# A change to a kernel

A Trainium2 kernel in Tile for eight cores. Each change is traced through the code before it is run; then its result is given, and at the end why.

## The inputs

From the reference program:

~~~python
kernel_name = 'mk_conv_seq_d1_conv_nhwc768_1b4fcf'
_drawn_inputs = setup_float32
def setup_float32(seed: int = 0):
    np.random.seed(seed)
    _w = jnp.asarray
    def _rec_inputs():
        import jax
        import jax.numpy as jnp
        _gk = jax.random.key(0)
        x = -4.65e-05 + 0.9999 * jax.random.normal(jax.random.fold_in(_gk, 1), (4, 128, 128, 768), jnp.float32)
        return x
    x = _rec_inputs()
    def _L0_conv_setup():
        import jax, jax.numpy as jnp
        import numpy as np
        HIDDEN = 768
        NUM_BLOCKS = 8
        BLOCK = HIDDEN // NUM_BLOCKS
        FACTOR = 1
        LAMBDA = 0.01
        SCALE = 0.02
        def _softshrink(v, lam):
            return jnp.sign(v) * jnp.maximum(jnp.abs(v) - lam, 0.0)
        key = jax.random.key(0)
        k0, k1, k2, k3, k4 = jax.random.split(key, 5)
        B, H, W, C = (4, 128, 128, HIDDEN)
        x = jax.random.normal(k0, (B, H, W, C), dtype=jnp.float32)
        w1 = SCALE * jax.random.normal(k1, (2, NUM_BLOCKS, BLOCK, BLOCK * FACTOR), dtype=jnp.float32)
        b1 = SCALE * jax.random.normal(k2, (2, NUM_BLOCKS, BLOCK * FACTOR), dtype=jnp.float32)
        w2 = SCALE * jax.random.normal(k3, (2, NUM_BLOCKS, BLOCK * FACTOR, BLOCK), dtype=jnp.float32)
        b2 = SCALE * jax.random.normal(k4, (2, NUM_BLOCKS, BLOCK), dtype=jnp.float32)
        return {'x': x, 'w1': w1, 'b1': b1, 'w2': w2, 'b2': b2}
    _L0_conv_all = _L0_conv_setup()
    _L0_conv_in = {k: v for k, v in _L0_conv_all.items() if k in ('w1', 'b1', 'w2', 'b2', )}
    del _L0_conv_all
    return {
        "x": x,
        "L0_conv_w1": _L0_conv_in["w1"],
        "L0_conv_b1": _L0_conv_in["b1"],
        "L0_conv_w2": _L0_conv_in["w2"],
        "L0_conv_b2": _L0_conv_in["b2"],
    }
def setup_float32(seed=0):
    import zlib
    import numpy as np
    out = dict(_drawn_inputs(seed))
    spreads = {}
    factors = {'L0_conv_b1': 8.0}
    for name, (base, spread) in spreads.items():
        noise = np.random.default_rng([zlib.crc32(name.encode()), seed]).standard_normal(out[name].shape)
        drawn = base * np.exp(spread * noise) if base else spread * noise
        out[name] = jnp.asarray(drawn.astype(out[name].dtype))
    for name, factor in factors.items():
        out[name] = (out[name] * factor).astype(out[name].dtype)
    return out
def setup_inputs():
    return {k: jnp.asarray(v).astype(jnp.bfloat16) for k, v in setup_float32(0).items()}
~~~

## The kernel

This version passes the check below.

~~~python
import numpy as np
import ml_dtypes
import concourse.bass as bass
from concourse import mybir
from concourse.replica_groups import get_cc_xor_peer_info
BF = mybir.dt.bfloat16
F32 = mybir.dt.float32
ALU = mybir.AluOpType
ACTF = mybir.ActivationFunctionType
POOL = mybir.EngineType.Pool
SP = mybir.EngineType.SP
PE = mybir.EngineType.PE
ACT = mybir.EngineType.Activation
DVE = mybir.EngineType.DVE
N = 128
C = 96
CH = 768
LAM = 0.01
NB = 4
def input_shard_spec():
    blk = ("core_a", "core_b", "hbm")
    return {
        "x": (None, None, None, blk),
        "L0_conv_w1": (None, blk, None, None),
        "L0_conv_b1": (None, blk, None),
        "L0_conv_w2": (None, blk, None, None),
        "L0_conv_b2": (None, blk, None),
    }
def _tables():
    th = 2 * np.pi / N
    s = 1 / np.sqrt(N)
    k = np.arange(N)
    kw = np.arange(65)
    ho = np.arange(1, 64)
    a = th * np.outer(k, kw)
    fwe = np.stack([np.cos(a), -np.sin(a)], -1).reshape(N, 130) * s
    fwo = np.stack([-np.sin(a), -np.cos(a)], -1).reshape(N, 130) * s
    rc = np.concatenate([np.cos(th * np.outer(kw, k)), np.sin(th * np.outer(ho, k))], 0) * s
    rc[0] *= 0.5
    rc[64] *= 0.5
    r5 = np.concatenate([np.cos(th * np.outer(k, kw)), np.sin(th * np.outer(k, ho))], 1) * s
    a2 = th * np.outer(np.arange(64), k)
    sg = (-1.0) ** k
    fe = np.stack([2 * np.cos(a2), -2 * np.sin(a2)], 1) * s
    fo = np.stack([2 * np.sin(a2), 2 * np.cos(a2)], 1) * s
    fe[0, 0], fe[0, 1] = s, sg * s
    fo[0, 0], fo[0, 1] = -sg * s, s
    eye = np.eye(N)
    flip = eye[(-k) % N]
    parts = {
        "fwe": fwe, "fwo": fwo, "rc": rc, "r5": r5,
        "fe": fe.reshape(N, N), "fo": fo.reshape(N, N),
        "me": (eye + flip) / 2, "md": (eye - flip) / 2, "mdn": -(eye - flip) / 2,
        "ih": eye / 2, "ihn": -eye / 2,
    }
    offs, o = {}, 0
    for n, v in parts.items():
        offs[n] = (o, o + v.shape[1])
        o += v.shape[1]
    return np.concatenate(list(parts.values()), 1).astype(ml_dtypes.bfloat16), offs
def kernel(tc, ins, outs):
    nc = tc.nc
    x, out = ins["x"], outs[0]
    tab, offs = _tables()
    xw = x.rearrange("b h w c -> b w h c")
    ow = out.rearrange("b h w c -> b w h c")
    with (
        tc.sbuf_pool(name="const", bufs=1) as cpool,
        tc.sbuf_pool(name="big", bufs=1) as big,
        tc.sbuf_pool(name="raw", bufs=2) as rawp,
        tc.sbuf_pool(name="gs", bufs=4) as gsp,
        tc.sbuf_pool(name="sh", bufs=3) as shp,
        tc.sbuf_pool(name="qs", bufs=2) as qsp,
        tc.psum_pool(name="ps", bufs=8) as pp,
    ):
        ct = cpool.tile([N, tab.shape[1]], BF, name="ct")
        hi = np.float32(ml_dtypes.bfloat16(-LAM))
        lamt = np.repeat([[hi], [-LAM - hi]], 192, 1).astype(ml_dtypes.bfloat16)
        T = {n: ct[:, a:b] for n, (a, b) in offs.items()}
        wm = cpool.tile([C + 1, 2, 192], BF, name="wm")
        w4r = cpool.tile([C + 3, 192], BF, name="w4r")
        w4i = cpool.tile([C, 192], BF, name="w4i")
        xfs = [big.tile([N, N, C], BF, name=f"xf{i}") for i in range(2)]
        a1 = big.tile([C + 1, N, 130], BF, name="a1")
        nc.vector.memset(a1[C:C + 1], 0.0)
        nc.vector.memset(a1[C:C + 1, 0:1, :], 1.0)
        osp = big.tile([N, N, C], BF, name="osp")
        eo = big.tile([N, C, N], BF, name="eo")
        spec = big.tile([N, 384], BF, name="spec")
        o1s = [big.tile([C + 3, 2, 2, N], BF, name=f"o1_{i}") for i in range(4)]
        for t in o1s:
            nc.vector.memset(t[C:C + 3], 1.0)
        stages = [big.tile([N, 8, CH], BF, name=f"stage{i}") for i in range(NB)]
        busy = {"A": 0.0, "V": 0.0}
        def evac(dst, src, n):
            if busy["A"] + n / 1.2 + 52 <= busy["V"] + n / 0.96 + 65:
                busy["A"] += n / 1.2 + 52
                nc.scalar.copy(dst, src)
            else:
                busy["V"] += n / 0.96 + 65
                nc.vector.tensor_copy(dst, src)
        raws = {}
        def fetch(u, q):
            lo, hi = 16 * q + 1, 112 - 16 * q
            n = 15 if q == 3 else 16
            if u == 0:
                if q == 0:
                    nc.sync.dma_start(out=osp[:, 0:1, :], in_=xw[u, :, 0:1, :])
                nc.sync.dma_start(out=osp[:, lo:lo + 16, :], in_=xw[u, :, lo:lo + 16, :])
                nc.scalar.dma_start(out=osp[:, 129 - lo - n:129 - lo, :], in_=xw[u, :, 129 - lo - n:129 - lo, :])
                raws[u, q] = osp[:, lo:lo + 16, :], osp[:, 128 - lo:112 - lo:-1, :], osp[:, 0:1, :]
            else:
                rt = rawp.tile([N, 33, C], BF, name="rt")
                nc.scalar.dma_start(out=rt[:, 0:16, :], in_=xw[u, :, lo:lo + 16, :])
                nc.scalar.dma_start(out=rt[:, 16:32, :], in_=xw[u, :, hi:hi + 16, :])
                if q == 3:
                    nc.scalar.dma_start(out=rt[:, 32:33, :], in_=xw[u, :, 0:1, :])
                raws[u, q] = rt[:, 0:16, :], rt[:, 31:15:-1, :], rt[:, 32:33, :]
        def fold(u, q):
            xf = xfs[u % 2]
            lo = 16 * q + 1
            n = 15 if q == 3 else 16
            ra, rv, r0 = raws.pop((u, q))
            nc.vector.tensor_add(xf[:, lo:lo + 16, :], ra, rv)
            (nc.gpsimd if u else nc.vector).tensor_sub(xf[:, 64 + lo:64 + lo + n, :], ra[:, 0:n], rv[:, 0:n])
            if q == 3:
                nc.gpsimd.tensor_add(xf[:, 0:1, :], r0, r0)
        def s1(u, q):
            xf = xfs[u % 2]
            lo = 16 * q + 1
            ev = list(range(lo, lo + 16)) + ([0] if q == 3 else [])
            od = list(range(64 + lo, 64 + lo + (15 if q == 3 else 16)))
            groups = []
            for lst in (ev, od):
                groups += [lst[g:g + 3] for g in range(0, 15, 3)] + [[r] for r in lst[15:]]
            for g in groups:
                ps = pp.tile([N, 512], F32, name="ps")
                for i, r in enumerate(g):
                    fw = T["fwe"] if r < 65 else T["fwo"]
                    nc.tensor.matmul(ps[0:C, i * 130:(i + 1) * 130], lhsT=xf[:, r, :], rhs=fw, start=True, stop=True)
                m = len(g)
                evac(a1[0:C, g[0]:g[0] + m, :], ps[0:C, 0:m * 130].rearrange("p (a b) -> p a b", a=m), m * 130)
                yield 67 * m
        def mix(kws, gs):
            m = len(kws)
            ps = pp.tile([N, 512], F32, name="ps")
            for i, kw in enumerate(kws):
                o = ps[:, i * 192:(i + 1) * 192]
                nc.tensor.matmul(o, lhsT=a1[:, :, 2 * kw], rhs=wm[:, 0, :], start=True, stop=False)
                nc.tensor.matmul(o, lhsT=a1[0:C, :, 2 * kw + 1], rhs=wm[0:C, 1, :], start=False, stop=True)
            evac(gs[:, 0:m * 192], ps[:, 0:m * 192], m * 192)
        def hdft(m, gs, o1):
            ps = pp.tile([N, 512], F32, name="ps")
            for ri in range(2):
                for i in range(m):
                    nc.tensor.matmul(ps[0:C, (ri * m + i) * N:(ri * m + i + 1) * N],
                                     lhsT=gs[:, i * 192 + ri * C:i * 192 + (ri + 1) * C], rhs=T["rc"],
                                     start=True, stop=True)
            busy["A"] += m * 213 + 52
            nc.scalar.activation(o1[0:C, :, 0:m, :], ps[0:C, 0:2 * m * N].rearrange("p (r a b) -> p r a b", r=2, a=m),
                                 ACTF.Relu)
        def mlp(m, o1):
            ps = pp.tile([N, 512], F32, name="ps")
            for i in range(m):
                o = ps[:, i * 192:(i + 1) * 192]
                nc.tensor.matmul(o, lhsT=o1[:, 0, i, :], rhs=w4r[:], start=True, stop=False)
                nc.tensor.matmul(o, lhsT=o1[0:C, 1, i, :], rhs=w4i[:], start=False, stop=True)
            sh = shp.tile([N, 384], BF, name="sh")
            busy["A"] += m * 160 + 52
            nc.scalar.activation(sh[:, 0:m * 192], ps[:, 0:m * 192], ACTF.Relu)
            return ps, sh
        def shrink(m, dst, ps, sh):
            busy["V"] += m * 200 + 65
            nc.vector.scalar_tensor_tensor(dst, ps[:, 0:m * 192], 2 * LAM, sh[:, 0:m * 192], op0=ALU.add, op1=ALU.min)
        def loop(u):
            todo = [(0, 64)] + [(k, k + 1) for k in range(1, 63, 2)] + [(63,)]
            n = len(todo)
            of = osp[:].rearrange("p s c -> p (s c)")
            gst, o1t, vt = {}, {}, {}
            for i in range(n + 5):
                if 0 <= i - 5:
                    kws = todo[i - 5]
                    dst = spec[:] if i == 5 else of[:, 2 * kws[0] * C:2 * (kws[0] + len(kws)) * C]
                    shrink(len(kws), dst, *vt.pop(i - 5))
                    if i == 5:
                        special()
                if i < n:
                    gst[i] = gsp.tile([N, 384], BF, name="gs")
                    mix(todo[i], gst[i])
                if 0 <= i - 2 < n:
                    o1t[i - 2] = o1s[(u * n + i) % 4]
                    hdft(len(todo[i - 2]), gst.pop(i - 2), o1t[i - 2])
                if 0 <= i - 4 < n:
                    vt[i - 4] = mlp(len(todo[i - 4]), o1t.pop(i - 4))
                yield 1050 if 4 <= i < n else 700
        def special():
            ps = pp.tile([N, 512], F32, name="ps")
            r0, i0, r6, i6 = (spec[:, j * C:(j + 1) * C] for j in range(4))
            nc.tensor.matmul(ps[:, 0:C], lhsT=T["me"], rhs=r0, start=True, stop=False)
            nc.tensor.matmul(ps[:, 0:C], lhsT=T["mdn"], rhs=i6, start=False, stop=True)
            nc.tensor.matmul(ps[:, C:2 * C], lhsT=T["md"], rhs=i0, start=True, stop=False)
            nc.tensor.matmul(ps[:, C:2 * C], lhsT=T["me"], rhs=r6, start=False, stop=True)
            evac(osp[:, 0:2, :], ps[:, 0:2 * C].rearrange("p (a b) -> p a b", a=2), 192)
        def s5(u):
            for g in range(0, C, 4):
                ps = pp.tile([N, 512], F32, name="ps")
                for i in range(4):
                    nc.tensor.matmul(ps[:, i * N:(i + 1) * N], lhsT=osp[:, :, g + i], rhs=T["r5"], start=True, stop=True)
                evac(eo[:, g:g + 4, :], ps[:].rearrange("p (a b) -> p a b", a=4), 512)
                yield
        def s6(u, j):
            xf = xfs[u % 2]
            st = stages[(u * 16 + j) % NB]
            last = j == 15
            h0 = 4 * j + 1
            nq = 3 if last else 4
            eoh = eo[:].rearrange("p c s -> p s c")
            def half(fm, im, col, row, n):
                ps = pp.tile([N, 512], F32, name="ps")
                nc.tensor.matmul(ps[:, 0:n * C], lhsT=T[fm], rhs=eoh[:, col:col + n, :], start=True, stop=False)
                nc.tensor.matmul(ps[:, 0:n * C], lhsT=T[im], rhs=xf[:, row:row + n, :], start=False, stop=True)
                return ps
            P = half("fe", "ih", h0, h0, 4)
            Q = half("fo", "ihn", 64 + h0, 64 + h0, nq)
            busy["A"] += 372
            busy["V"] += 930
            pv = P[:, 0:4 * C].rearrange("p (a b) -> p a b", a=4)
            qs = qsp.tile([N, 4, C], F32, name="qs")
            nc.scalar.copy(qs[:, 0:nq, :], Q[:, 0:nq * C].rearrange("p (a b) -> p a b", a=nq))
            qv = qs[:, 0:nq, :]
            nc.vector.tensor_sub(st[:, 0:nq, 0:C], pv[:, 0:nq], qv)
            if last:
                nc.scalar.copy(st[:, 3:4, 0:C], pv[:, 3:4])
                nc.vector.tensor_add(st[:, 6:3:-1, 0:C], pv[:, 0:nq], qv)
                Z = half("fe", "ih", 0, 0, 1)
                nc.scalar.copy(st[:, 7:8, 0:C], Z[:, 0:C].unsqueeze(1))
            else:
                nc.vector.tensor_add(st[:, 7:3:-1, 0:C], pv, qv)
        with tc.collective(replica_groups=[list(range(8))], shared_outs=[s[:] for s in stages], sems=2 * NB) as cc:
            arr, crd = cc.sems[:NB], cc.sems[NB:]
            stores = {}
            def send(u, j):
                i = u * 16 + j
                b = i % NB
                st = stages[b]
                h0 = 4 * j + 1
                for arm in tc.SwitchCoreId([POOL, SP], n=128):
                    r = arm.logical % 8
                    if r:
                        p = get_cc_xor_peer_info(arm.logical, r)
                        if i >= NB:
                            cc.wait_inc(crd[b], 1, block_collective=True)
                        cc.remote_dma_fused([bass.RemoteDMATransfer(
                            dma_engine_mask=p.peer_dma_mask,
                            pieces=[([st[:, q, 0:C]],
                                     [bass.Dst(st[:, q, r * C:(r + 1) * C], rid=p.peer_routing_id, pnc=p.peer_pid,
                                               write_sem=arr[b].sem)]) for q in range(8)])])
                    else:
                        cc.wait_entry_barrier(synchronizes=[st[:]])
                        tot = sum(bin(get_cc_xor_peer_info(arm.logical + q, q).peer_dma_mask).count("1")
                                  for q in range(1, 8))
                        cc.wait_inc(arr[b], tot, acquire=[st[:]])
                        if j == 15:
                            stores.setdefault((i, arm.logical), []).append(nc.sync.dma_start(out=ow[u, :, 61:68, :], in_=st[:, 0:7, :]))
                            stores.setdefault((i, arm.logical), []).append(nc.sync.dma_start(out=ow[u, :, 0:1, :], in_=st[:, 7:8, :]))
                        else:
                            stores.setdefault((i, arm.logical), []).append(nc.sync.dma_start(out=ow[u, :, h0:h0 + 4, :], in_=st[:, 0:4, :]))
                            stores.setdefault((i, arm.logical), []).append(nc.sync.dma_start(out=ow[u, :, 125 - h0:129 - h0, :], in_=st[:, 4:8, :]))
            def credit(i):
                if i < 0 or i + NB >= 64:
                    return
                b = i % NB
                for arm in tc.SwitchCoreId([POOL], n=128):
                    if arm.logical % 8 == 0:
                        ps = [get_cc_xor_peer_info(arm.logical, q) for q in range(1, 8)]
                        used, ts = 0, []
                        for p in sorted(ps, key=lambda p: bin(p.peer_dma_mask).count("1")):
                            m = p.peer_dma_mask & ~used
                            m &= -m
                            used |= m
                            ts.append(bass.RemoteDMATransfer(dma_engine_mask=m, dsts=[bass.Dst(
                                None, rid=p.peer_routing_id, pnc=p.peer_pid, write_sem=crd[b].sem)]))
                        sig = cc.remote_dma_fused(ts)
                        for d in stores[i, arm.logical]:
                            tc.add_manual_dep(sig.ins, d.ins.name, mybir.DependencyInfo(
                                mybir.DependencyClass.Sync, mybir.DependencyReason.DATA), reason="stage chunk stored")
            def main():
                for q in range(4):
                    fetch(0, q)
                for q in range(4):
                    fold(0, q)
                    run(s1(0, q))
                for k, _ in enumerate(loop(0)):
                    if k in (2, 3, 14, 20):
                        fetch(1, (2, 3, 14, 20).index(k))
                    if k in (12, 18, 24, 30):
                        fold(1, (12, 18, 24, 30).index(k))
                run(s5(0))
                for u in range(4):
                    total, done = (0, 0) if u == 3 else (128 * 67 + 33 * 1050 + 4 * 700, 0)
                    def nxt(u=u):
                        if u < 3:
                            for q in range(4):
                                yield from s1(u + 1, q)
                            yield from loop(u + 1)
                    g = nxt()
                    for j in range(16):
                        s6(u, j)
                        send(u, j)
                        credit(u * 16 + j - 2)
                        if u < 2 and j in (1, 2, 8, 12):
                            fetch(u + 2, (1, 2, 8, 12).index(j))
                        while done < total * j / 15:
                            d = next(g, None)
                            if d is None:
                                break
                            done += d
                        if u < 2 and j % 4 == 3:
                            fold(u + 2, j // 4)
                    for _ in g:
                        pass
                    if u < 3:
                        run(s5(u + 1))
            def run(g):
                for _ in g:
                    pass
            nc.scalar.dma_start(out=ct[:], in_=nc.inline_tensor(tab, name="dft_tables")[:, :])
            w1, w2 = ins["L0_conv_w1"], ins["L0_conv_w2"]
            b1, b2 = ins["L0_conv_b1"], ins["L0_conv_b2"]
            for p in range(2):
                nc.gpsimd.dma_start(out=wm[0:C, 0, p * C:(p + 1) * C], in_=w1[p, 0])
                nc.gpsimd.dma_start(out=wm[C:C + 1, 0, p * C:(p + 1) * C], in_=b1[p])
                nc.gpsimd.dma_start(out=w4r[0:C, p * C:(p + 1) * C], in_=w2[p, 0])
                nc.gpsimd.dma_start(out=w4r[C:C + 1, p * C:(p + 1) * C], in_=b2[p])
            nc.gpsimd.tensor_copy(wm[0:C, 1, C:], wm[0:C, 0, 0:C])
            nc.gpsimd.tensor_scalar_mul(wm[0:C, 1, 0:C], wm[0:C, 0, C:], -1.0)
            nc.gpsimd.tensor_copy(w4i[:, C:], w4r[0:C, 0:C])
            nc.gpsimd.tensor_scalar_mul(w4i[:, 0:C], w4r[0:C, C:], -1.0)
            nc.gpsimd.tensor_scalar_mul(wm[C:C + 1, 0, :], wm[C:C + 1, 0, :], 2 * N ** 0.5)
            nc.gpsimd.dma_start(out=w4r[C + 1:C + 3, :], in_=nc.inline_tensor(lamt, name="lam_rows")[:, :])
            with tc.manual_schedule(engines={PE, ACT, DVE}):
                main()
~~~

## The check

Each version is built for the chip and then run in the instruction-level simulator with its race detector on. The run must end, and the outputs must be finite and agree with the reference within bounds. A version can fail by a data race, a semaphore race, a deadlock, NaN or inf, wrong values, a read of memory that it has not written, or a refusal by the build. The simulator fills memory that was never written with NaN and refuses most reads of bytes that still belong to an earlier tile. Tile gives a tile its slot at its first write; tiles of one tag take their slots in the order in which the code first writes them, while other ready work may be reordered; a deadlock over slots is found when the kernel is built.

## Change 1, to the kernel above

~~~diff
--- before.py
+++ after.py
@@ -67,7 +67,7 @@
     with (
         tc.sbuf_pool(name="const", bufs=1) as cpool,
         tc.sbuf_pool(name="big", bufs=1) as big,
-        tc.sbuf_pool(name="raw", bufs=2) as rawp,
+        tc.sbuf_pool(name="raw", bufs=4) as rawp,
         tc.sbuf_pool(name="gs", bufs=4) as gsp,
         tc.sbuf_pool(name="sh", bufs=3) as shp,
         tc.sbuf_pool(name="qs", bufs=2) as qsp,
@@ -76,20 +76,21 @@
         ct = cpool.tile([N, tab.shape[1]], BF, name="ct")
         hi = np.float32(ml_dtypes.bfloat16(-LAM))
         lamt = np.repeat([[hi], [-LAM - hi]], 192, 1).astype(ml_dtypes.bfloat16)
+        ind = np.zeros((1, N, 130), ml_dtypes.bfloat16)
+        ind[0, 0] = 1
         T = {n: ct[:, a:b] for n, (a, b) in offs.items()}
         wm = cpool.tile([C + 1, 2, 192], BF, name="wm")
         w4r = cpool.tile([C + 3, 192], BF, name="w4r")
         w4i = cpool.tile([C, 192], BF, name="w4i")
         xfs = [big.tile([N, N, C], BF, name=f"xf{i}") for i in range(2)]
         a1 = big.tile([C + 1, N, 130], BF, name="a1")
-        nc.vector.memset(a1[C:C + 1], 0.0)
-        nc.vector.memset(a1[C:C + 1, 0:1, :], 1.0)
+        nc.gpsimd.dma_start(out=a1[C:C + 1], in_=nc.inline_tensor(ind, name="row0_mask")[:, :, :])
         osp = big.tile([N, N, C], BF, name="osp")
         eo = big.tile([N, C, N], BF, name="eo")
         spec = big.tile([N, 384], BF, name="spec")
         o1s = [big.tile([C + 3, 2, 2, N], BF, name=f"o1_{i}") for i in range(4)]
         for t in o1s:
-            nc.vector.memset(t[C:C + 3], 1.0)
+            nc.gpsimd.memset(t[C:C + 3], 1.0)
         stages = [big.tile([N, 8, CH], BF, name=f"stage{i}") for i in range(NB)]
         busy = {"A": 0.0, "V": 0.0}
         def evac(dst, src, n):
@@ -101,38 +102,36 @@
                 nc.vector.tensor_copy(dst, src)
         raws = {}
         def fetch(u, q):
-            lo, hi = 16 * q + 1, 112 - 16 * q
-            n = 15 if q == 3 else 16
+            lo = 8 * q + 1
+            n = 7 if q == 7 else 8
             if u == 0:
-                if q == 0:
+                if q == 7:
                     nc.sync.dma_start(out=osp[:, 0:1, :], in_=xw[u, :, 0:1, :])
-                nc.sync.dma_start(out=osp[:, lo:lo + 16, :], in_=xw[u, :, lo:lo + 16, :])
+                nc.sync.dma_start(out=osp[:, lo:lo + 8, :], in_=xw[u, :, lo:lo + 8, :])
                 nc.scalar.dma_start(out=osp[:, 129 - lo - n:129 - lo, :], in_=xw[u, :, 129 - lo - n:129 - lo, :])
-                raws[u, q] = osp[:, lo:lo + 16, :], osp[:, 128 - lo:112 - lo:-1, :], osp[:, 0:1, :]
+                raws[u, q] = osp[:, lo:lo + 8, :], osp[:, 128 - lo:120 - lo:-1, :], osp[:, 0:1, :]
             else:
-                rt = rawp.tile([N, 33, C], BF, name="rt")
-                nc.scalar.dma_start(out=rt[:, 0:16, :], in_=xw[u, :, lo:lo + 16, :])
-                nc.scalar.dma_start(out=rt[:, 16:32, :], in_=xw[u, :, hi:hi + 16, :])
-                if q == 3:
-                    nc.scalar.dma_start(out=rt[:, 32:33, :], in_=xw[u, :, 0:1, :])
-                raws[u, q] = rt[:, 0:16, :], rt[:, 31:15:-1, :], rt[:, 32:33, :]
+                rt = rawp.tile([N, 17, C], BF, name="rt")
+                nc.scalar.dma_start(out=rt[:, 0:8, :], in_=xw[u, :, lo:lo + 8, :])
+                nc.scalar.dma_start(out=rt[:, 8:16, :], in_=xw[u, :, 121 - lo:129 - lo, :])
+                if q == 7:
+                    nc.scalar.dma_start(out=rt[:, 16:17, :], in_=xw[u, :, 0:1, :])
+                raws[u, q] = rt[:, 0:8, :], rt[:, 15:7:-1, :], rt[:, 16:17, :]
         def fold(u, q):
             xf = xfs[u % 2]
-            lo = 16 * q + 1
-            n = 15 if q == 3 else 16
+            lo = 8 * q + 1
+            n = 7 if q == 7 else 8
             ra, rv, r0 = raws.pop((u, q))
-            nc.vector.tensor_add(xf[:, lo:lo + 16, :], ra, rv)
+            (nc.gpsimd if u == 1 else nc.vector).tensor_add(xf[:, lo:lo + 8, :], ra, rv)
             (nc.gpsimd if u else nc.vector).tensor_sub(xf[:, 64 + lo:64 + lo + n, :], ra[:, 0:n], rv[:, 0:n])
-            if q == 3:
+            if q == 7:
                 nc.gpsimd.tensor_add(xf[:, 0:1, :], r0, r0)
         def s1(u, q):
             xf = xfs[u % 2]
-            lo = 16 * q + 1
-            ev = list(range(lo, lo + 16)) + ([0] if q == 3 else [])
-            od = list(range(64 + lo, 64 + lo + (15 if q == 3 else 16)))
-            groups = []
-            for lst in (ev, od):
-                groups += [lst[g:g + 3] for g in range(0, 15, 3)] + [[r] for r in lst[15:]]
+            lo = 8 * q + 1
+            ev = list(range(lo, lo + 8))
+            od = list(range(64 + lo, 64 + lo + (7 if q == 7 else 8)))
+            groups = [lst[g:g + 3] for lst in (ev, od) for g in (0, 3, 6)] + ([[0]] if q == 7 else [])
             for g in groups:
                 ps = pp.tile([N, 512], F32, name="ps")
                 for i, r in enumerate(g):
@@ -182,8 +181,8 @@
                     kws = todo[i - 5]
                     dst = spec[:] if i == 5 else of[:, 2 * kws[0] * C:2 * (kws[0] + len(kws)) * C]
                     shrink(len(kws), dst, *vt.pop(i - 5))
-                    if i == 5:
-                        special()
+                if i == 8:
+                    special()
                 if i < n:
                     gst[i] = gsp.tile([N, 384], BF, name="gs")
                     mix(todo[i], gst[i])
@@ -285,22 +284,24 @@
                             tc.add_manual_dep(sig.ins, d.ins.name, mybir.DependencyInfo(
                                 mybir.DependencyClass.Sync, mybir.DependencyReason.DATA), reason="stage chunk stored")
             def main():
-                for q in range(4):
+                for q in range(8):
                     fetch(0, q)
-                for q in range(4):
+                for q in range(8):
                     fold(0, q)
                     run(s1(0, q))
+                at = (2, 3, 4, 5, 12, 16, 20, 24)
                 for k, _ in enumerate(loop(0)):
-                    if k in (2, 3, 14, 20):
-                        fetch(1, (2, 3, 14, 20).index(k))
-                    if k in (12, 18, 24, 30):
-                        fold(1, (12, 18, 24, 30).index(k))
+                    for q in range(8):
+                        if k == at[q]:
+                            fetch(1, q)
+                        if k == at[q] + 7:
+                            fold(1, q)
                 run(s5(0))
                 for u in range(4):
                     total, done = (0, 0) if u == 3 else (128 * 67 + 33 * 1050 + 4 * 700, 0)
                     def nxt(u=u):
                         if u < 3:
-                            for q in range(4):
+                            for q in range(8):
                                 yield from s1(u + 1, q)
                             yield from loop(u + 1)
                     g = nxt()
@@ -308,15 +309,15 @@
                         s6(u, j)
                         send(u, j)
                         credit(u * 16 + j - 2)
-                        if u < 2 and j in (1, 2, 8, 12):
-                            fetch(u + 2, (1, 2, 8, 12).index(j))
+                        if u < 2 and j % 2 == 0:
+                            fetch(u + 2, j // 2)
                         while done < total * j / 15:
                             d = next(g, None)
                             if d is None:
                                 break
                             done += d
-                        if u < 2 and j % 4 == 3:
-                            fold(u + 2, j // 4)
+                        if u < 2 and j % 2 == 1:
+                            fold(u + 2, j // 2)
                     for _ in g:
                         pass
                     if u < 3:
~~~

### Trace

1. The diff, hunk by hunk.
   - Pool `raw` goes from 2 to 4 buffers.
   - A host array `ind` of shape (1,128,130) is added. Row 96 of `a1` is filled by a `gpsimd` DMA instead of two vector memsets. Rows 96..98 of the `o1s` tiles are set by `nc.gpsimd.memset`.
   - `fetch`, `fold` and `s1` work in 8 chunks of 8 rows instead of 4 of 16. `rt` has 17 rows. For u == 1 the add moves to Pool.
   - `special()` moves from i == 5 to i == 8.
   - `main` fetches at k = 2,3,4,5,12,16,20,24 and folds 7 later. In the u loop it fetches at even j and folds at odd j.

2. SBUF space, per partition in bytes.
   - `ct` has 130+130+128·4+128·5 = 1412 columns, 2824 bytes, padded to 2848. `wm` 768, `w4r` 384 and `w4i` 384 bring the sum to 4384.
   - `xfs` 49152 gives 53536; `a1` 33280 gives 86816; `osp` and `eo` 49152 give 135968; `spec` 768 gives 136736; `o1s` 4096 gives 140832; `stages` 49152 gives 189984.
   - `rt` is 17·96·2 = 3264, times 4 = 13056, giving 203040. `gs` 3072, `sh` 2304 and `qs` 3072 give 211488.
   - The Trainium skill's SBUF page gives about 208 KiB usable, about 212,800 bytes, so about 1,300 remain. The old `rt` took 12672, so growth is 384 bytes. It fits in the tiles printed.

3. Row 96 of `a1`. Is the mask the same and is the operand legal?
   - `ind[0, 0] = 1` sets 130 ones at s = 0 and zero elsewhere, which is what the two memsets left.
   - `a1[C:C + 1]` is [1,128,130] and the source `[:, :, :]` is (1,128,130), both bf16, so there is no cast. One row is 33280 contiguous bytes.
   - The first reader is `lhsT=a1[:, :, 2 * kw]` in `mix`, a tracked read after the write. `evac` writes only partitions 0..95, so nothing overwrites the mask.

4. `nc.gpsimd.memset(t[C:C + 3], 1.0)` targets SBUF, starts at partition 96 and covers three rows. The only other writer, the Relu in `hdft`, writes `o1[0:C, ...]`. `mlp` reads `o1[:, 0, i, :]`, all 99 rows, after both. Pool may write SBUF, so the engine is legal.

5. `fetch` for u = 0. Does every row of `osp` get written before it is folded?
   - q = 0: lo = 1, n = 8; sync loads 1..8, scalar loads 120..127; the reversed view 127:119:-1 is 127..120.
   - q = 3: lo = 25; rows 25..32 and 96..103; view 103..96.
   - q = 7: lo = 57, n = 7; sync loads 57..64 and row 0, scalar loads 65..71; the view 71:63:-1 is 71..64. Row 64 comes from the sync load of the same q.
   - Row 0 is loaded at q == 7, and `fold` uses `r0` only there. Covered.

6. `fetch` for u ≥ 1. `rt[:, 8:16]` takes x rows 121-lo..128-lo: 120..127 at q = 0, 64..71 at q = 7. View 15:7:-1 gives 128-lo downward, so row lo pairs with 128-lo. `rt` row 16 is written only at q == 7 and read only in the q == 7 branch of `fold`; for other q the view is made but not used. No unwritten byte is read.

7. `fold` and `s1` indices.
   - `fold` writes xf lo..lo+7 and 64+lo..64+lo+n-1: q = 0 gives 1..8 and 65..72, q = 7 gives 57..64 and 121..127, plus row 0.
   - `s1` groups for 8 rows are 3,3,2; for the 7 odd rows of q = 7 they are 3,3,1; then [0]. Each is contiguous from `g[0]`, and 3·130 = 390 fits the 512-column bank.
   - Row 64 is below 65, so it takes `fwe`. Over 8 q values rows 0..127 appear once each, so the 128·67 budget still holds.

8. Could `rt` slots deadlock in the first loop?
   - `loop(0)` has n = 33 and yields k = 0..37; the last fold, k = 31, is reached.
   - Fetches 0..3 take slots 0..3 at k = 2..5. Folds 0..3 come at 9..12. At k = 12 the q loop traces fold(1,3) and then fetch(1,4), whose slot 0 was freed by fold(1,0) at k = 9. Fetches 5, 6, 7 at 16, 20, 24 need folds 1, 2, 3, all earlier in the code.
   - The ACT queue can wait for a Pool fold, but that fold needs only an earlier ACT DMA. No cycle follows.

9. Does `fold(u + 2, q)` overwrite `xf` rows that `s6(u, ·)` still needs, since both use `xfs[u % 2]`?
   - It runs at j = 2q+1, after `s6(u, j)`. By then `s6` has read rows up to 4(2q+1)+4 = 8q+8, exactly the top row the fold writes; the odd half matches at 64+8q+8.
   - q = 0 at j = 1: read 1..8, written 1..8. q = 3 at j = 7: written 25..32, read through 32. q = 7 at j = 15: `s6` has read 61..64, 125..127 and row 0 through `Z`; the fold then writes 57..64, 121..127 and 0.
   - The next `s6` starts at 8q+9. Write-after-read order comes from the tracked accesses.

10. In the u loop fetch(u+2, j//2) at even j precedes its fold at j+1, so at most one `rt` is outstanding in code order. Could Pool block across cores? The fold at j follows `send(u, j)` and `credit(i - 2)`; its DMA was issued after `s6` of j-1. `send(i)` on the seven sending cores needs core 0's credit for i-4, traced before. All these dependences point to earlier work, so cores do not close a ring. `arr` and `crd` lines are untouched.

11. `special()` at i == 8. `spec` is written by `shrink` at i == 5 and next in the following image, after this read. `special` writes `osp` rows 0 and 1; other shrinks start at row 2·1 = 2 and end at 127. i runs to 37, so 8 is reached once per image, before `s5`. Its `ps` is evacuated at once; only one `mlp` tile stays held between iterations, far below 8 slots.

12. The Pool `tensor_add` for u == 1 has bf16 SBUF operands in one dtype, as the neighbouring `tensor_sub` does, with no PSUM operand. `xfs[1]` has no earlier reader then.

13. No fault was found. The riskiest new access is the finer fold into `xfs[u % 2]` under `s6`, closed by `if u < 2 and j % 2 == 1:` after `s6(u, j)`, with 8q+8 = 4j+4. The tight space sum leaves some residual risk. The forecast is a pass.

Verdict before the run: it passes the check (chance of passing: 87 in 100).

### Result

The version passed the check.

## Why change 1 passed

A near version read memory that it had not written, or went out of bounds:

~~~text
concourse.bass_interp.WorkerFailure: Worker process crashed during simulation: 1 (exit code 1), 2 (exit code 1), 3 (exit code 1), 4 (exit code 1), 5 (exit code 1), 6 (exit code 1), 7 (exit code 1), 8 (exit code 1)
Worker 1 raised RuntimeError: Attempt to read data for sbuf tensor a1_121 (id: 12) accessed memory that's partially uninitialized
(The other workers' errors are in this exception's `raised`, and on stderr.)
~~~

From that version to this one:

~~~diff
--- before.py
+++ after.py
@@ -130,10 +130,7 @@
             xf = xfs[u % 2]
             lo = 8 * q + 1
-            ev = list(range(lo, lo + 8)) + ([0] if q == 7 else [])
+            ev = list(range(lo, lo + 8))
             od = list(range(64 + lo, 64 + lo + (7 if q == 7 else 8)))
-            groups = [lst[g:g + 3] for lst in (ev, od) for g in (0, 3, 6)]
-            if q < 7:
-                groups[2].append(None)
-            groups = [[r for r in g if r is not None] for g in groups]
+            groups = [lst[g:g + 3] for lst in (ev, od) for g in (0, 3, 6)] + ([[0]] if q == 7 else [])
             for g in groups:
                 ps = pp.tile([N, 512], F32, name="ps")
~~~

The change could most easily have broken in `s1`. There `evac` writes `a1[0:C, g[0]:g[0] + m, :]`, so each group must list consecutive rows starting at `g[0]`. The deciding rule comes from the code: row 0 needs its own group.

In this version `ev` holds 8 rows and is cut 3, 3, 2. At q = 7 that gives 57..59, 60..62 and 63, 64, and `+ ([[0]] if q == 7 else [])` adds row 0 alone, which lands in `a1` row 0.

The near version added 0 to `ev` at q = 7. Its third group was 63, 64, 0, evacuated into rows 63..65. Row 0's result therefore overwrote row 65, filled at q = 0, and partitions 0..95 of `a1` row 0 stayed unwritten. Only partition 96 had its mask. Its `append(None)` lines did nothing, since the next line filtered None out.

The message "sbuf tensor a1_121 ... partially uninitialized" fits this. The reader is likely `lhsT=a1[:, :, 2 * kw]` in `mix`, which takes all 128 rows; the message names no instruction. With row 0 initialised, row 65 would still have been wrong, which is not run.

The remaining risk, the finer fold, does no harm because `fold(u + 2, j // 2)` at odd j = 2q+1 writes up to 8q+8, the last row `s6(u, j)` reads, and likewise up to 64+8q+8 in the odd half (127 at q = 7).

On a chip. No chip run of this version is shown, and a pass in the simulator leaves that open.

The trace in hindsight. The forecast was right. Step 7 decided it: it lists the groups 3, 3, 2, then 3, 3, 1 and [0], and tests that each is contiguous from `g[0]`, the property the near version lost. Step 13 ranks the fold as riskiest, and its bound 4j+4 = 8q+8 recounts. The space sum in step 2 recounts to 211488 bytes, about 1,300 below the usable space of about 212,800. The result settles the doubts over space (step 2), `rt` slots (step 8), credits across cores (step 10) and the later `special()` (step 11).

To carry over. When a loop's chunk size changes and results are copied out in groups as one contiguous range from the first index, list each group's indices, above all where a wrapped row such as 0 joins the last chunk.
